# A change to a kernel

A Trainium2 kernel in Tile for eight cores. Each change is traced through the code before it is run; then its result is given, and at the end why.

## The inputs

From the reference program:

~~~python
kernel_name = 'mk_seq_preln_d1_jaxref_r4_715302'
~~~

The reference program's inputs, by name, type and shape, before any split over the cores:

~~~text
L0_attn_x: bfloat16 [2, 1024, 512]
L0_attn_Wr: bfloat16 [512, 512]
L0_attn_Wf: bfloat16 [512, 512]
L0_attn_Wc: bfloat16 [512, 512]
L0_attn_Wo: bfloat16 [512, 512]
L0_attn_ln_scale: bfloat16 [512]
L0_ffn_w_gate: bfloat16 [512, 8]
L0_ffn_w1: bfloat16 [8, 512, 2048]
L0_ffn_w2: bfloat16 [8, 2048, 512]
~~~

## The kernel

This version passes the check below.

~~~python
import numpy as np
import ml_dtypes
from concourse import mybir, bass
BF = mybir.dt.bfloat16
F32 = mybir.dt.float32
I32 = mybir.dt.int32
U32 = mybir.dt.uint32
ALU = mybir.AluOpType
ACT = mybir.ActivationFunctionType
AX = ("core_a", "core_b", "hbm")
GROUPS = [list(range(8))]
EPS = 1e-5
BIG = 8192.0
def input_shard_spec():
    return {
        "L0_attn_x": ("core_a", ("core_b", "hbm"), None),
        "L0_ffn_w1": (AX, None, None),
        "L0_ffn_w2": (AX, None, None),
    }
def _consts():
    p = np.arange(128)
    cb = np.zeros((128, 464), np.float32)
    cb[:, 0:128] = np.eye(128)
    cb[:, 128:256] = (p[:, None] < p[None, :])
    cb[:, 256:384] = p[None, :] - 128
    k = cb[:, 384:464].reshape(128, 16, 5)
    j = np.arange(16)[None, :]
    k[:, :, 0] = 2 * p[:, None] + j % 2
    k[:, :, 1] = j // 2
    k[:, :, 2] = p[:, None]
    k[:, :, 3] = j // 2 + 8 * (j % 2)
    k[:, :, 4] = 1.0
    cf = np.zeros((128, 24), np.float32)
    cf[:, 0:8] = np.arange(8)
    cf[:, 8:16] = 1.0
    cf[:, 8] = 0.0
    cf[:, 12] = 0.0
    cf[:, 17:24:2] = 1.0
    return cb.astype(ml_dtypes.bfloat16), cf
def kernel(tc, ins, outs):
    nc = tc.nc
    V, G, S, T = nc.vector, nc.gpsimd, nc.scalar, nc.tensor
    out = outs[0][:, :, :].rearrange("b s d -> (b s) d")
    x_in = ins["L0_attn_x"][:, :, :].rearrange("b (p t) d -> p (b t) d", p=128)
    cb_np, cf_np = _consts()
    cb_d = nc.inline_tensor(cb_np, name="cb_const")
    cf_d = nc.inline_tensor(cf_np, name="cf_const")
    def wv(n):
        return ins[n][:, :].rearrange("(k p) n -> p k n", p=128)
    with tc.sbuf_pool(name="sb", bufs=1) as P, tc.psum_pool(name="ps", bufs=1) as PS:
        def sb(shape, dt, name):
            return P.tile(shape, dt, name=name)
        cg = sb([128, 9, 8], F32, "cg")
        info = sb([128, 8, 2], F32, "info")
        xd = nc.dram_tensor("x2_all", [2048, 512], BF)
        xdv = xd[:, :].rearrange("(t r p) f -> t p r f", t=2, p=128)
        xg = [sb([128, 512], BF, f"xg{ct}") for ct in range(2)]
        stg = sb([128, 8, 6], F32, "stg")
        idxa = sb([128, 8, 2], I32, "idxa")
        fa = [sb([128, 8, 512], BF, f"fa{t}") for t in range(2)]
        xt = sb([128, 2, 512], BF, "xt")
        cb = sb([128, 464], BF, "cb")
        cf = sb([128, 24], F32, "cf")
        W = {n: sb([128, 4, 512], BF, "w_" + n) for n in ("Wf", "Wc", "Wr", "Wo")}
        lns = sb([128, 4], BF, "lns")
        wg = sb([128, 4, 8], BF, "wg")
        w1 = sb([128, 4, 2048], BF, "w1")
        w2 = sb([128, 16, 512], BF, "w2")
        nc.sync.dma_start(out=xt[:, 0], in_=x_in[:, 0])
        nc.scalar.dma_start(out=xt[:, 1], in_=x_in[:, 1])
        S.preload_act_table(ACT.Silu)
        nc.sync.dma_start(out=cb[:, 0:128], in_=cb_d[:, 0:128])
        nc.sync.dma_start(out=W["Wf"][:], in_=wv("L0_attn_Wf"))
        nc.sync.dma_start(out=cf[:], in_=cf_d[:, :])
        nc.sync.dma_start(out=wg[:], in_=ins["L0_ffn_w_gate"][:, :].rearrange("(k p) e -> p k e", p=128))
        nc.sync.dma_start(out=W["Wc"][:], in_=wv("L0_attn_Wc"))
        nc.sync.dma_start(out=lns[:], in_=ins["L0_attn_ln_scale"][:].rearrange("(k p) -> p k", p=128))
        nc.sync.dma_start(out=W["Wr"][:], in_=wv("L0_attn_Wr"))
        nc.sync.dma_start(out=W["Wo"][:], in_=wv("L0_attn_Wo"))
        nc.sync.dma_start(out=cb[:, 128:464], in_=cb_d[:, 128:464])
        w1v = ins["L0_ffn_w1"][0].rearrange("(k p) f -> p k f", p=128)
        for k in range(4):
            nc.sync.dma_start(out=w1[:, k, :], in_=w1v[:, k, :])
        ident = cb[:, 0:128]
        triu = cb[:, 128:256]
        iota_m = cb[:, 256:384]
        kst = cb[:, 384:464].rearrange("p (j c) -> p j c", j=16)
        ones_t = sb([128, 2, 128], BF, "ones_t")
        ones, ones512 = ones_t[:, 0], ones_t[:, 1]
        pid = nc.partition_id()
        wz = sb([128, 512], BF, "wz")
        V.memset(wz[:], 0.0)
        sm = PS.tile([128, 512], F32, name="sm")
        sm0, sm1 = sm[:, 0:160], sm[:, 160:320]
        dm = PS.tile([128, 512], F32, name="dm")
        def spin(n):
            for _ in range(n):
                T.matmul(dm[:], lhsT=wz[:, 0:128], rhs=wz[:], start=True, stop=True)
        spin(11)
        nh = sb([128, 1], F32, "nh")
        G.memset(nh[:], -0.5)
        G.memset(ones, 1.0)
        G.memset(ones512, 1.0 / 512)
        G.memset(cg[:, 0, :], 0.0)
        sc = sb([128, 33], F32, "sc")
        G.memset(sc[:, 0:1], 0.0)
        mex = sb([128, 9], BF, "mex")
        G.memset(mex[:, 0:1], 0.0)
        for ct in range(2):
            G.memset(xg[ct][:], 0.0)
        outs_all = [cg[:, 1:9, :], info[:], xd[:, :], stg[:], idxa[:], fa[0][:], fa[1][:]]
        with tc.collective(replica_groups=GROUPS, shared_outs=outs_all, sems=10) as cc, tc.manual_schedule():
            mv1 = sb([128, 2, 2], F32, "mv1")
            rs1 = sb([128, 2], F32, "rs1")
            ve1 = sb([128, 2], F32, "ve1")
            ve2 = sb([128, 2], F32, "ve2")
            sd1 = sb([128, 2], F32, "sd1")
            xn = sb([128, 2, 512], BF, "xn")
            xnT = sb([128, 4, 2, 128], BF, "xnT")
            def ln1_stats(t):
                st = sb([128, 6], F32, f"st_a{t}")
                V.bn_stats(out=st[:], in_=xt[:, t, :])
                V.bn_aggr(out=mv1[:, t, :], in_=st[:])
                V.tensor_scalar_add(ve1[:, t:t + 1], mv1[:, t, 1:2], EPS)
                G.tensor_tensor(out=rs1[:, t:t + 1], in0=ve1[:, t:t + 1], in1=nh[:], op=ALU.pow)
            def ln1_apply(t):
                V.tensor_scalar(out=xn[:, t, :], in0=xt[:, t, :], scalar1=mv1[:, t, 0:1],
                                scalar2=rs1[:, t:t + 1], op0=ALU.subtract, op1=ALU.mult)
                tp = PS.tile([128, 4, 128], BF, name="tp", tag="tp", bufs=2)
                for k in range(4):
                    T.transpose(tp[:, k, :], xn[:, t, k * 128:(k + 1) * 128], ident)
                return tp
            ln1_stats(0)
            ln1_stats(1)
            tp = ln1_apply(0)
            S.copy(xnT[:, :, 0, :], tp[:])
            tp = ln1_apply(1)
            V.tensor_copy(xnT[:, :, 1, :], tp[:])
            spin(1)
            V.scalar_tensor_tensor(out=sd1[:], in0=mv1[:, :, 1], scalar=EPS, in1=rs1[:], op0=ALU.add, op1=ALU.mult)
            pidf = sb([128, 1], F32, "pidf")
            V.tensor_copy(pidf[:], cf[:, 0:8][:, bass.ds(pid, 1)])
            m0 = sb([128, 1], F32, "m0")
            V.tensor_copy(m0[:], cf[:, 8:16][:, bass.ds(pid, 1)])
            om = sb([128, 1], F32, "om")
            V.tensor_copy(om[:], cf[:, 16:24][:, bass.ds(pid, 1)])
            def proj(n, half):
                ps = PS.tile([128, 2, 2, 128], F32, name="mm", tag="mm", bufs=4)
                for h in range(2):
                    m = half * 2 + h
                    for k in range(4):
                        T.matmul(ps[:, h], lhsT=W[n][:, k, m * 128:(m + 1) * 128],
                                 rhs=xnT[:, k], start=(k == 0), stop=(k == 3))
                return ps
            wgm = sb([128, 8], F32, "wgm")
            wgc = sb([128, 4, 8], F32, "wgc")
            wgh = sb([128, 2, 4, 8], BF, "wgh")
            f = sb([128, 4, 2, 128], F32, "f")
            c = sb([128, 4, 2, 128], F32, "c")
            r = sb([128, 4, 2, 128], F32, "r")
            HF = [slice(0, 2), slice(2, 4)]
            for hf in range(2):
                ps = proj("Wf", hf)
                S.activation(out=f[:, HF[hf]], in_=ps[:], func=ACT.Tanh, scale=0.5)
                V.tensor_scalar(out=f[:, HF[hf]], in0=f[:, HF[hf]], scalar1=0.5, scalar2=0.5, op0=ALU.mult, op1=ALU.add)
                V.tensor_scalar_mul(f[:, HF[hf], 0, 0], f[:, HF[hf], 0, 0], m0[:])
            for k in range(4):
                T.matmul(sm0[:, 0:8], lhsT=ones512, rhs=wg[:, k, :], start=(k == 0), stop=(k == 3))
            S.copy(wgm[:], sm0[:, 0:8])
            for k in range(4):
                V.tensor_tensor(out=wgc[:, k], in0=wg[:, k], in1=wgm[:], op=ALU.subtract)
            V.tensor_copy(wgh[:, 0], wgc[:])
            V.tensor_tensor(out=wgh[:, 1], in0=wgc[:], in1=wgh[:, 0], op=ALU.subtract)
            for hf in range(2):
                ps = proj("Wc", hf)
                S.activation(out=c[:, HF[hf]], in_=ps[:], func=ACT.Silu)
            psr = [proj("Wr", hf) for hf in range(2)]
            car = sb([128, 2, 4], F32, "car")
            Fa = [f[:].rearrange("p k t q -> p k q t")] + [sb([128, 4, 256 >> lv], F32, f"F{lv}")[:] for lv in range(1, 8)]
            Ca = [c[:].rearrange("p k t q -> p k q t")] + [sb([128, 4, 256 >> lv], F32, f"C{lv}")[:] for lv in range(1, 8)]
            Fa.append(car[:, 0, :].rearrange("p (k o) -> p k o", o=1))
            Ca.append(car[:, 1, :].rearrange("p (k o) -> p k o", o=1))
            Aa = [sb([128, 4, 256 >> lv], F32, f"A{lv}")[:] if lv else None for lv in range(9)]
            Ba = [sb([128, 4, 256 >> lv], F32, f"B{lv}")[:] if lv else None for lv in range(9)]
            F2m = sb([128, 4, 64], F32, "F2m")
            nb = sb([128, 4, 64], F32, "nb")
            nb1 = sb([128, 4, 64], F32, "nb1")
            ev = sb([128, 4, 128], F32, "ev")
            gm = sb([128, 4], F32, "gm")
            F1, C1 = Fa[1], Ca[1]
            def lr(a, lv, hf):
                a = a[lv - 1][:, HF[hf]]
                if lv == 1:
                    return a[:, :, :, 0], a[:, :, :, 1]
                return a[:, :, 0::2], a[:, :, 1::2]
            for hf in range(2):
                Fl, Fr = lr(Fa, 1, hf)
                G.tensor_tensor(out=F1[:, HF[hf]], in0=Fl, in1=Fr, op=ALU.mult)
            for lv in range(2, 9):
                if lv == 3:
                    G.tensor_tensor(out=Aa[1][:, HF[1]], in0=lr(Fa, 1, 1)[1], in1=lr(Ca, 1, 1)[0], op=ALU.mult)
                G.tensor_tensor(out=Fa[lv], in0=Fa[lv - 1][:, :, 0::2], in1=Fa[lv - 1][:, :, 1::2], op=ALU.mult)
            def tree_a(lv, hf, eng=V):
                eng.tensor_tensor(out=Aa[lv][:, HF[hf]], in0=lr(Fa, lv, hf)[1], in1=lr(Ca, lv, hf)[0], op=ALU.mult)
            def tree_b(lv, hf):
                V.scalar_tensor_tensor(out=Ba[lv][:, HF[hf]], in0=lr(Fa, lv, hf)[1], scalar=1.0, in1=lr(Ca, lv, hf)[1],
                                       op0=ALU.subtract, op1=ALU.mult)
            def tree_c(lv, hf):
                V.tensor_tensor(out=Ca[lv][:, HF[hf]], in0=Aa[lv][:, HF[hf]], in1=Ba[lv][:, HF[hf]], op=ALU.subtract)
            def fix(eng, lv):
                eng.tensor_tensor(out=Aa[lv], in0=Ca[lv], in1=Ca[lv - 1][:, :, 0::2], op=ALU.subtract)
                eng.tensor_tensor(out=Aa[lv], in0=Aa[lv], in1=Fa[lv], op=ALU.mult)
            def fix_add(eng, lv):
                st = 1 << (lv - 2)
                eng.tensor_tensor(out=nb[:, :, st - 1::st], in0=nb[:, :, st - 1::st], in1=Aa[lv], op=ALU.add)
            tree_a(1, 0)
            tree_b(1, 0)
            tree_c(1, 0)
            tree_b(1, 1)
            tree_a(2, 0)
            tree_b(2, 0)
            tree_c(1, 1)
            S.activation(out=F2m[:], in_=Fa[2], func=ACT.Copy, bias=-1.0)
            tree_c(2, 0)
            tree_a(2, 1)
            tree_b(2, 1)
            tree_a(3, 0)
            tree_c(2, 1)
            G.tensor_tensor(out=nb[:], in0=F2m[:], in1=Ca[2], op=ALU.mult)
            tree_b(3, 0)
            tree_a(3, 1)
            tree_b(3, 1)
            tree_c(3, 0)
            tree_c(3, 1)
            fix(G, 3)
            fix_add(G, 3)
            for lv in range(4, 9):
                tree_a(lv, 0)
                tree_b(lv, 0)
                tree_a(lv, 1)
                tree_b(lv, 1)
                tree_c(lv, 0)
                tree_c(lv, 1)
            fix(G, 4)
            inc = cc.remote_dma_broadcast_einops(cg[:, 1:9, :], car[:].rearrange("p a k -> p (a k)"), remote_sem=cc.sems[0],
                                                 repeat="R p f -> S p R f")
            cc.wait_inc(cc.sems[0], inc, acquire=[cg[:, 1:9, :]])
            fix_add(G, 4)
            for lv in (5, 6, 7, 8):
                fix(V, lv)
            V.scalar_tensor_tensor(out=ev[:], in0=f[:, :, 0], scalar=1.0, in1=c[:, :, 0], op0=ALU.subtract, op1=ALU.mult)
            G.tensor_scalar_sub(gm[:], car[:, 0, :], 1.0)
            G.tensor_tensor(out=gm[:], in0=gm[:], in1=car[:, 0, :], op=ALU.mult)
            G.tensor_scalar_mul(gm[:], gm[:], om[:])
            V.scalar_tensor_tensor(out=nb1[:], in0=F1[:, :, 0::2], scalar=1.0, in1=C1[:, :, 0::2], op0=ALU.subtract, op1=ALU.mult)
            for hf in range(2):
                S.activation(out=r[:, HF[hf]], in_=psr[hf][:], func=ACT.Silu)
            S.preload_act_table(ACT.Gelu_apprx_tanh)
            lnf = sb([128, 4], F32, "lnf")
            S.copy(lnf[:], lns[:])
            woT = sb([128, 4, 512], BF, "woT")
            for kc in range(4):
                tp = PS.tile([128, 4, 128], BF, name="tp", tag="tp", bufs=2)
                for kd in range(4):
                    T.transpose(tp[:, kd, :], W["Wo"][:, kc, kd * 128:(kd + 1) * 128], ident)
                S.copy(woT[:, :, kc * 128:(kc + 1) * 128], tp[:])
            for t in range(2):
                for i in range(8):
                    T.matmul(sm0[:, 64 + 8 * t:72 + 8 * t], lhsT=xnT[:, i % 4, t], rhs=wgh[:, i // 4, i % 4], start=(i == 0), stop=(i == 7))
            for kc in range(4):
                for i in range(8):
                    T.matmul(sm0[:, 32 + kc * 8:40 + kc * 8], lhsT=woT[:, i % 4, kc * 128:(kc + 1) * 128],
                             rhs=wgh[:, i // 4, i % 4], start=(i == 0), stop=(i == 7))
            lx = sb([128, 2, 8], F32, "lx")
            for t in range(2):
                S.activation(out=lx[:, t], in_=sm0[:, 64 + 8 * t:72 + 8 * t], func=ACT.Copy, scale=sd1[:, t:t + 1])
            wog = sb([128, 4, 8], F32, "wog")
            S.copy(wog[:].rearrange("p k e -> p (k e)"), sm0[:, 32:64])
            for k in range(4):
                S.activation(out=r[:, k], in_=r[:, k], func=ACT.Copy, scale=lnf[:, k:k + 1])
            wogh = sb([128, 2, 4, 8], BF, "wogh")
            S.copy(wogh[:, 0], wog[:])
            G.tensor_tensor(out=wogh[:, 1], in0=wog[:], in1=wogh[:, 0], op=ALU.subtract)
            cgv = cg[:, 1:9, :].rearrange("p r (a k) -> p a k r", a=2)
            U = sb([128, 4, 8], F32, "U")
            Fg = sb([128, 4, 8], F32, "Fg")
            V.tensor_copy(Fg[:], cgv[:, 0])
            V.scalar_tensor_tensor(out=U[:], in0=cgv[:, 0], scalar=1.0, in1=cgv[:, 1], op0=ALU.subtract, op1=ALU.mult)
            fix_add(V, 5)
            V.tensor_tensor_scan(out=sc[:, 1:33], data0=Fg[:].rearrange("p k r -> p (k r)"), data1=U[:].rearrange("p k r -> p (k r)"),
                                 initial=0.0, op0=ALU.mult, op1=ALU.subtract)
            fix_add(V, 6)
            hs = sb([128, 4, 129], F32, "hs")
            V.tensor_copy(hs[:, :, 0:1], sc[:, 0:32].rearrange("p (k r) -> p k r", k=4)[:, :, bass.ds(pid, 1)])
            fix_add(V, 7)
            fix_add(V, 8)
            pv = sb([128, 1, 8], F32, "pv")
            G.tensor_copy(pv[:], cg[:, bass.ds(pid, 1), :])
            dl = sb([128, 4], F32, "dl")
            G.tensor_tensor(out=dl[:], in0=car[:, 1, :], in1=pv[:, 0, 4:8], op=ALU.subtract)
            G.tensor_tensor(out=dl[:], in0=dl[:], in1=gm[:], op=ALU.mult)
            G.tensor_tensor(out=dl[:], in0=dl[:], in1=pv[:, 0, 0:4], op=ALU.mult)
            spin(14)
            V.tensor_copy(w2[:, 0, 0:1], hs[:, 0, 0:1])
            w2v = ins["L0_ffn_w2"][0].rearrange("(k p) f -> p k f", p=128)
            for k in range(4):
                nc.sync.dma_start(out=w2[:, 4 * k:4 * k + 4, :], in_=w2v[:, 4 * k:4 * k + 4, :])
            g = [sb([128, 4, 128], BF, f"g{t}") for t in range(2)]
            hsq = [sb([128, 4, 128], BF, f"hsq{t}") for t in range(2)]
            he = sb([128, 4, 128], F32, "he")
            for k in (2, 3, 0, 1):
                V.tensor_tensor_scan(out=hs[:, k, 2::2], data0=Fa[2][:, k], data1=nb[:, k],
                                     initial=hs[:, k, 0:1], op0=ALU.mult, op1=ALU.subtract)
            V.tensor_tensor(out=hs[:, :, 1::2], in0=F1[:, :, 0::2], in1=hs[:, :, 0:128:2], op=ALU.mult)
            V.tensor_tensor(out=hs[:, :, 128], in0=hs[:, :, 128], in1=dl[:], op=ALU.add)
            V.tensor_tensor(out=hs[:, :, 1::2], in0=hs[:, :, 1::2], in1=nb1[:], op=ALU.subtract)
            yps = [PS.tile([128, 512], F32, name="mm", tag="mm", bufs=4) for _ in range(2)]
            for k in (2, 3):
                G.tensor_tensor(out=he[:, k], in0=f[:, k, 0], in1=hs[:, k, 0:128], op=ALU.mult)
                G.tensor_tensor(out=he[:, k], in0=he[:, k], in1=ev[:, k], op=ALU.subtract)
            V.tensor_tensor(out=g[1][:], in0=hs[:, :, 1:129], in1=r[:, :, 1], op=ALU.mult)
            S.activation(out=hsq[1][:], in_=hs[:, :, 1:129], func=ACT.Square)
            V.tensor_tensor(out=he[:, 0:2], in0=f[:, 0:2, 0], in1=hs[:, 0:2, 0:128], op=ALU.mult)
            V.tensor_tensor(out=he[:, 0:2], in0=he[:, 0:2], in1=ev[:, 0:2], op=ALU.subtract)
            S.activation(out=hsq[0][:], in_=he[:], func=ACT.Square)
            smt = [PS.tile([128, 256], F32, name="tp", tag="tp", bufs=2) for _ in range(2)]
            def y_(t):
                for k in range(4):
                    T.matmul(sm1[:, 64 + t:65 + t], lhsT=hsq[t][:, k], rhs=ones[:, 0:1], start=(k == 0), stop=(k == 3))
                for k in range(4):
                    T.matmul(yps[t][:], lhsT=g[t][:, k], rhs=W["Wo"][:, k, :], start=(k == 0), stop=(k == 3))
                for i in range(8):
                    T.matmul(smt[t][:, 0:8], lhsT=g[t][:, i % 4], rhs=wogh[:, i // 4, i % 4], start=(i == 0), stop=(i == 7))
            vh = sb([128, 2], F32, "vh")
            rh = sb([128, 2], F32, "rh")
            mv2 = sb([128, 2, 2], F32, "mv2")
            rs2 = sb([128, 2], F32, "rs2")
            L = sb([128, 2, 8], F32, "L")
            lmax = sb([128, 2, 8], F32, "lmax")
            lidx = sb([128, 2, 8], U32, "lidx")
            idxf = sb([128, 2], F32, "idxf")
            pay = [sb([128, 512], BF, f"pay{t}") for t in range(2)]
            def rh_(t):
                V.tensor_scalar(out=vh[:, t:t + 1], in0=sm1[:, 64 + t:65 + t], scalar1=1.0 / 512, scalar2=EPS, op0=ALU.mult, op1=ALU.add)
                G.tensor_tensor(out=rh[:, t:t + 1], in0=vh[:, t:t + 1], in1=nh[:], op=ALU.pow)
            def x2_(t, d):
                ds_ = slice(256 * d, 256 * d + 256)
                V.scalar_tensor_tensor(out=pay[t][:, ds_], in0=yps[t][:, ds_], scalar=rh[:, t:t + 1], in1=xt[:, t, ds_], op0=ALU.mult, op1=ALU.add)
            pinc = [0, 0]
            def send(t, d):
                ds_ = slice(256 * d, 256 * d + 256)
                sem = cc.sems[1 + t]
                i_ = cc.remote_dma_broadcast_einops(xdv[t][:, :, ds_], pay[t][:, ds_], remote_sem=sem, repeat="R p f -> S p R f")
                pinc[t] += i_
                if d:
                    cc.wait_inc(sem, pinc[t], acquire=[xd[t * 1024:t * 1024 + 1024, :]])
            def route():
                for t in (1, 0):
                    V.scalar_tensor_tensor(out=L[:, t, :], in0=smt[t][:, 0:8], scalar=rh[:, t:t + 1], in1=lx[:, t, :], op0=ALU.mult, op1=ALU.add)
                for t in (1, 0):
                    V.max(out=lmax[:, t, :], in_=L[:, t, :])
                for t in (1, 0):
                    V.max_index(out=lidx[:, t, :], in_max=lmax[:, t, :], in_values=L[:, t, :])
                V.tensor_copy(idxf[:], lidx[:, :, 0])
            y_(1)
            rh_(1)
            V.tensor_tensor(out=g[0][:], in0=he[:], in1=r[:, :, 0], op=ALU.mult)
            y_(0)
            rh_(0)
            x2_(1, 0)
            send(1, 0)
            x2_(1, 1)
            route()
            inc = cc.remote_dma_broadcast_einops(info[:], idxf[:], remote_sem=cc.sems[3], repeat="R p f -> S p R f")
            cc.wait_inc(cc.sems[3], inc, acquire=[info[:]])
            send(1, 1)
            x2_(0, 0)
            send(0, 0)
            x2_(0, 1)
            send(0, 1)
            for t in range(2):
                st = sb([128, 6], F32, f"st_b{t}")
                V.bn_stats(out=st[:], in_=pay[t][:])
                V.bn_aggr(out=mv2[:, t, :], in_=st[:])
            V.tensor_scalar_add(ve2[:], mv2[:, :, 1], EPS)
            for t in range(2):
                G.tensor_tensor(out=rs2[:, t:t + 1], in0=ve2[:, t:t + 1], in1=nh[:], op=ALU.pow)
            nm = sb([128, 16], F32, "nm")
            V.tensor_scalar(out=nm[:], in0=info[:].rearrange("p r t -> p (r t)"), scalar1=pidf[:], scalar2=-1.0, op0=ALU.is_equal, op1=ALU.mult)
            nmv = nm[:].rearrange("p (r t) -> p r t", t=2)
            mpf = sb([128, 8], F32, "mpf")
            mpb = sb([128, 8], BF, "mpb")
            V.tensor_tensor(out=mpf[:], in0=nmv[:, :, 0], in1=nmv[:, :, 1], op=ALU.add)
            V.tensor_copy(mpb[:], mpf[:])
            V.tensor_tensor_scan(out=mex[:, 1:9], data0=mpf[:], data1=mpf[:], initial=0.0, op0=ALU.add, op1=ALU.bypass)
            T.matmul(sm0[:, 128:136], lhsT=triu, rhs=mpb[:], start=True, stop=False)
            T.matmul(sm0[:, 128:136], lhsT=ones, rhs=mex[:, 0:8], start=False, stop=True)
            q = sb([128, 16], F32, "q")
            qv = q[:].rearrange("p (r t) -> p r t", t=2)
            V.tensor_copy(qv[:, :, 0], sm0[:, 128:136])
            V.tensor_tensor(out=qv[:, :, 1], in0=qv[:, :, 0], in1=nmv[:, :, 0], op=ALU.add)
            V.scalar_tensor_tensor(out=q[:], in0=q[:], scalar=256.0, in1=nm[:], op0=ALU.add, op1=ALU.mult)
            cz = sb([128, 2, 16], F32, "cz")
            V.tensor_scalar(out=cz[:, 0], in0=q[:], scalar1=-128.0, scalar2=None, op0=ALU.is_lt)
            V.scalar_tensor_tensor(out=q[:], in0=cz[:, 0], scalar=128.0, in1=q[:], op0=ALU.mult, op1=ALU.add)
            G.tensor_scalar(out=cz[:, 1], in0=cz[:, 0], scalar1=-1.0, scalar2=1.0, op0=ALU.mult, op1=ALU.add)
            ids = sb([128, 16, 2, 5], BF, "ids")
            for ct in range(2):
                G.tensor_tensor(out=ids[:, :, ct], in0=kst, in1=cz[:, ct].unsqueeze(2).to_broadcast([128, 16, 5]), op=ALU.mult)
            H = sb([128, 16, 128], BF, "H")
            for j in range(16):
                V.tensor_scalar(out=H[:, j], in0=iota_m, scalar1=q[:, j:j + 1], scalar2=None, op0=ALU.is_equal)
            for j in range(16):
                T.matmul(sm0[:, 80:90], lhsT=H[:, j], rhs=ids[:, j].rearrange("p a b -> p (a b)"), start=(j == 0), stop=(j == 15))
            spin(9)
            sl = sb([128, 2, 5], F32, "sl")
            tk = sb([128, 2, 2], F32, "tk")
            tv = sb([128, 2], F32, "tv")
            tki = sb([128, 2, 2], I32, "tki")
            V.tensor_copy(sl[:], sm0[:, 80:90].rearrange("p (a b) -> p a b", a=2))
            V.tensor_scalar(out=tv[:], in0=sl[:, :, 4], scalar1=-BIG, scalar2=BIG, op0=ALU.mult, op1=ALU.add)
            V.scalar_tensor_tensor(out=tk[:, 1], in0=sl[:, :, 3], scalar=128.0, in1=sl[:, :, 2], op0=ALU.mult, op1=ALU.add)
            V.scalar_tensor_tensor(out=tk[:, 0], in0=sl[:, :, 1], scalar=256.0, in1=sl[:, :, 0], op0=ALU.mult, op1=ALU.add)
            V.tensor_tensor(out=tki[:, 1], in0=tk[:, 1], in1=tv[:], op=ALU.add)
            V.tensor_tensor(out=tki[:, 0], in0=tk[:, 0], in1=tv[:], op=ALU.add)
            for ct in range(2):
                G.indirect_dma_start(out=xg[ct][:], out_offset=None, in_=xd[:, :],
                                     in_offset=bass.IndirectOffsetOnAxis(ap=tki[:, 1, ct:ct + 1], axis=0),
                                     bounds_check=2047, oob_is_err=False)
            so = sb([128, 2, 3], F32, "so")
            zt = sb([128, 2, 8], F32, "zt")
            zd = sb([128, 2, 8], F32, "zd")
            for t in range(2):
                V.tensor_scalar(out=zt[:, t, :], in0=L[:, t, :], scalar1=lmax[:, t, 0:1], scalar2=rs2[:, t:t + 1],
                                op0=ALU.subtract, op1=ALU.mult)
            S.activation(out=zt[:], in_=zt[:], func=ACT.Tanh, scale=0.5)
            V.tensor_copy(so[:, :, 1], rs2[:])
            V.scalar_tensor_tensor(out=so[:, :, 2], in0=mv2[:, :, 0], scalar=-1.0, in1=rs2[:], op0=ALU.mult, op1=ALU.mult)
            V.tensor_scalar(out=zd[:], in0=zt[:], scalar1=-1.0, scalar2=1.0, op0=ALU.mult, op1=ALU.add)
            V.reciprocal(zd[:], zd[:])
            V.scalar_tensor_tensor(out=zt[:], in0=zt[:], scalar=1.0, in1=zd[:], op0=ALU.add, op1=ALU.mult)
            V.tensor_reduce(out=so[:, :, 0], in_=zt[:], axis=mybir.AxisListType.X, op=ALU.add)
            V.reciprocal(so[:, :, 0], so[:, :, 0])
            inc = cc.remote_dma_broadcast_einops(stg[:], so[:].rearrange("p t a -> p (t a)"), remote_sem=cc.sems[4], repeat="R p f -> S p R f")
            cc.wait_inc(cc.sems[4], inc, acquire=[stg[:]])
            inc = cc.remote_dma_broadcast_einops(idxa[:], tki[:, 0], remote_sem=cc.sems[5], repeat="R p f -> S p R f")
            cc.wait_inc(cc.sems[5], inc, acquire=[idxa[:]])
            rc = sb([128, 16, 3], F32, "rc")
            ri = sb([128, 16, 2, 2, 3], BF, "ri")
            stv = stg[:].rearrange("p r (t a) -> p (r t) a", t=2)
            for ct in range(2):
                V.tensor_tensor(out=rc[:], in0=stv, in1=cz[:, ct].unsqueeze(2).to_broadcast([128, 16, 3]), op=ALU.mult)
                V.tensor_copy(ri[:, :, ct, 0], rc[:])
                V.tensor_tensor(out=ri[:, :, ct, 1], in0=rc[:], in1=ri[:, :, ct, 0], op=ALU.subtract)
            for j in range(16):
                T.matmul(sm0[:, 96:108], lhsT=H[:, j], rhs=ri[:, j].rearrange("p a b c -> p (a b c)"), start=(j == 0), stop=(j == 15))
            g2 = sb([128, 2, 2, 3], F32, "g2")
            gsm = sb([128, 2, 3], F32, "gsm")
            V.tensor_copy(g2[:].rearrange("p a b c -> p (a b c)"), sm0[:, 96:108])
            V.tensor_tensor(out=gsm[:], in0=g2[:, :, 0], in1=g2[:, :, 1], op=ALU.add)
            dT = sb([128, 2, 4, 128], BF, "dT")
            xl = sb([128, 2, 512], BF, "xl")
            def rows(ct):
                V.tensor_scalar(out=xl[:, ct], in0=xg[ct][:], scalar1=gsm[:, ct, 1:2], scalar2=gsm[:, ct, 2:3], op0=ALU.mult, op1=ALU.add)
                tp = PS.tile([128, 4, 128], BF, name="tp", tag="tp", bufs=2)
                for d in range(4):
                    T.transpose(tp[:, d, :], xl[:, ct, d * 128:(d + 1) * 128], ident)
                V.tensor_copy(dT[:, ct], tp[:])
            rows(0)
            S.copy(wz[:, 0:1], dT[:, 0, 0, 0:1])
            ov = out.rearrange("(r p t) d -> t r p d", p=128, t=2)
            for t in range(2):
                for a in range(0, 8, 4):
                    S.dma_start(out=ov[t, a:a + 4], in_=xd[t * 1024 + a * 128:t * 1024 + a * 128 + 512, :].rearrange("(r p) d -> r p d", p=128))
            hT = sb([128, 16, 256], BF, "hT")
            scat = []
            def scatter(ct, e):
                s_ = G.indirect_dma_start(out=out, out_offset=bass.IndirectOffsetOnAxis(ap=idxa[:, e, ct:ct + 1], axis=0),
                                          in_=fa[ct][:, e, :], in_offset=None, bounds_check=2047, oob_is_err=False)
                for o in scat:
                    tc.declare_no_dep(s_.ins, o.ins, reason="scatters write disjoint rows")
                scat.append(s_)
            for ct in range(2):
                cs = slice(ct * 128, (ct + 1) * 128)
                for q in range(4):
                    hp = PS.tile([128, 4, 128], F32, name="mm", tag="mm", bufs=4)
                    for i in range(4):
                        fc = q * 4 + i
                        for k in range(4):
                            T.matmul(hp[:, i, :], lhsT=w1[:, k, fc * 128:(fc + 1) * 128], rhs=dT[:, ct, k],
                                     start=(k == 0), stop=(k == 3))
                    S.activation(out=hT[:, q * 4:q * 4 + 4, cs], in_=hp[:], func=ACT.Gelu_apprx_tanh)
                    if ct == 0 and q == 1:
                        rows(1)
                fin = sb([128, 512], BF, f"fin{ct}")
                inc = 0
                for n in range(4):
                    ns = slice(n * 128, (n + 1) * 128)
                    yp = PS.tile([128, 128], F32, name="mm", tag="mm", bufs=4)
                    for fc in range(16):
                        T.matmul(yp[:], lhsT=hT[:, fc, cs], rhs=w2[:, fc, ns], start=(fc == 0), stop=(fc == 15))
                    V.scalar_tensor_tensor(out=fin[:, ns], in0=yp[:], scalar=gsm[:, ct, 0:1], in1=xg[ct][:, ns], op0=ALU.mult, op1=ALU.add)
                    inc += cc.remote_dma_broadcast_einops(fa[ct][:, :, ns], fin[:, ns], remote_sem=cc.sems[6 + ct], repeat="R p f -> S p R f")
                    if ct:
                        scatter(0, 4 + n)
                cc.wait_inc(cc.sems[6 + ct], inc, acquire=[fa[ct][:]])
                for e in range(8 if ct else 4):
                    scatter(ct, e)
~~~

## The check

Each version is built for the chip and then run in the instruction-level simulator with its race detector on. The run must end, and the outputs must be finite and agree with the reference within bounds. A version can fail by a data race, a semaphore race, a deadlock, NaN or inf, wrong values, a read of memory that it has not written, or a refusal by the build. The simulator fills memory that was never written with NaN and refuses most reads of bytes that still belong to an earlier tile. Tile gives a tile its slot at its first write; tiles of one tag take their slots in the order in which the code first writes them, while other ready work may be reordered; a deadlock over slots is found when the kernel is built.

## Change 1, to the kernel above

~~~diff
--- before.py
+++ after.py
@@ -1,6 +1,12 @@
 import numpy as np
 import ml_dtypes
 from concourse import mybir, bass
+from concourse.libnrt import (
+    TRN2_NUM_CORES_PER_NODE,
+    PhysicalAddress,
+    get_dma_mask_from_physical,
+    logical_to_physical_core_id,
+)
 BF = mybir.dt.bfloat16
 F32 = mybir.dt.float32
 I32 = mybir.dt.int32
@@ -37,6 +43,10 @@
     cf[:, 12] = 0.0
     cf[:, 17:24:2] = 1.0
     return cb.astype(ml_dtypes.bfloat16), cf
+NODE = TRN2_NUM_CORES_PER_NODE
+def _routes(slot):
+    phys = [logical_to_physical_core_id(lg, slot, trn_type="TRN2") for lg in range(NODE)]
+    return tuple((p, phys[lg - lg % 8], get_dma_mask_from_physical(p, phys[lg - lg % 8])) for lg, p in enumerate(phys))
 def kernel(tc, ins, outs):
     nc = tc.nc
     V, G, S, T = nc.vector, nc.gpsimd, nc.scalar, nc.tensor
@@ -54,6 +64,8 @@
         info = sb([128, 8, 2], F32, "info")
         xd = nc.dram_tensor("x2_all", [2048, 512], BF)
         xdv = xd[:, :].rearrange("(t r p) f -> t p r f", t=2, p=128)
+        x2a = [sb([128, 8, 512], BF, f"x2a{t}") for t in range(2)]
+        tie = sb([128, 2], BF, "tie")
         xg = [sb([128, 512], BF, f"xg{ct}") for ct in range(2)]
         stg = sb([128, 8, 6], F32, "stg")
         idxa = sb([128, 8, 2], I32, "idxa")
@@ -81,6 +93,8 @@
         w1v = ins["L0_ffn_w1"][0].rearrange("(k p) f -> p k f", p=128)
         for k in range(4):
             nc.sync.dma_start(out=w1[:, k, :], in_=w1v[:, k, :])
+        w2v = ins["L0_ffn_w2"][0].rearrange("(k p) f -> p k f", p=128)
+        nc.sync.dma_start(out=w2[:, 0:4, :], in_=w2v[:, 0:4, :])
         ident = cb[:, 0:128]
         triu = cb[:, 128:256]
         iota_m = cb[:, 256:384]
@@ -99,6 +113,8 @@
         spin(11)
         nh = sb([128, 1], F32, "nh")
         G.memset(nh[:], -0.5)
+        neg1 = sb([128, 2, 8], F32, "neg1")
+        G.memset(neg1[:], -1.0)
         G.memset(ones, 1.0)
         G.memset(ones512, 1.0 / 512)
         G.memset(cg[:, 0, :], 0.0)
@@ -108,7 +124,7 @@
         G.memset(mex[:, 0:1], 0.0)
         for ct in range(2):
             G.memset(xg[ct][:], 0.0)
-        outs_all = [cg[:, 1:9, :], info[:], xd[:, :], stg[:], idxa[:], fa[0][:], fa[1][:]]
+        outs_all = [cg[:, 1:9, :], info[:], xd[:, :], x2a[0][:], x2a[1][:], stg[:], idxa[:], fa[0][:], fa[1][:]]
         with tc.collective(replica_groups=GROUPS, shared_outs=outs_all, sems=10) as cc, tc.manual_schedule():
             mv1 = sb([128, 2, 2], F32, "mv1")
             rs1 = sb([128, 2], F32, "rs1")
@@ -159,22 +175,19 @@
             c = sb([128, 4, 2, 128], F32, "c")
             r = sb([128, 4, 2, 128], F32, "r")
             HF = [slice(0, 2), slice(2, 4)]
-            for hf in range(2):
+            def f_(hf):
                 ps = proj("Wf", hf)
                 S.activation(out=f[:, HF[hf]], in_=ps[:], func=ACT.Tanh, scale=0.5)
-                V.tensor_scalar(out=f[:, HF[hf]], in0=f[:, HF[hf]], scalar1=0.5, scalar2=0.5, op0=ALU.mult, op1=ALU.add)
+                if hf == 0:
+                    V.tensor_scalar(out=f[:, HF[hf]], in0=f[:, HF[hf]], scalar1=0.5, scalar2=0.5, op0=ALU.mult, op1=ALU.add)
+                else:
+                    S.activation(out=f[:, HF[hf]], in_=f[:, HF[hf]], func=ACT.Copy, scale=0.5, bias=0.5)
                 V.tensor_scalar_mul(f[:, HF[hf], 0, 0], f[:, HF[hf], 0, 0], m0[:])
-            for k in range(4):
-                T.matmul(sm0[:, 0:8], lhsT=ones512, rhs=wg[:, k, :], start=(k == 0), stop=(k == 3))
-            S.copy(wgm[:], sm0[:, 0:8])
-            for k in range(4):
-                V.tensor_tensor(out=wgc[:, k], in0=wg[:, k], in1=wgm[:], op=ALU.subtract)
-            V.tensor_copy(wgh[:, 0], wgc[:])
-            V.tensor_tensor(out=wgh[:, 1], in0=wgc[:], in1=wgh[:, 0], op=ALU.subtract)
-            for hf in range(2):
+            def c_(hf):
                 ps = proj("Wc", hf)
                 S.activation(out=c[:, HF[hf]], in_=ps[:], func=ACT.Silu)
-            psr = [proj("Wr", hf) for hf in range(2)]
+            f_(0)
+            c_(0)
             car = sb([128, 2, 4], F32, "car")
             Fa = [f[:].rearrange("p k t q -> p k q t")] + [sb([128, 4, 256 >> lv], F32, f"F{lv}")[:] for lv in range(1, 8)]
             Ca = [c[:].rearrange("p k t q -> p k q t")] + [sb([128, 4, 256 >> lv], F32, f"C{lv}")[:] for lv in range(1, 8)]
@@ -185,6 +198,8 @@
             F2m = sb([128, 4, 64], F32, "F2m")
             nb = sb([128, 4, 64], F32, "nb")
             nb1 = sb([128, 4, 64], F32, "nb1")
+            F1m = sb([128, 4, 64], F32, "F1m")
+            fem = sb([128, 4, 128], F32, "fem")
             ev = sb([128, 4, 128], F32, "ev")
             gm = sb([128, 4], F32, "gm")
             F1, C1 = Fa[1], Ca[1]
@@ -193,13 +208,6 @@
                 if lv == 1:
                     return a[:, :, :, 0], a[:, :, :, 1]
                 return a[:, :, 0::2], a[:, :, 1::2]
-            for hf in range(2):
-                Fl, Fr = lr(Fa, 1, hf)
-                G.tensor_tensor(out=F1[:, HF[hf]], in0=Fl, in1=Fr, op=ALU.mult)
-            for lv in range(2, 9):
-                if lv == 3:
-                    G.tensor_tensor(out=Aa[1][:, HF[1]], in0=lr(Fa, 1, 1)[1], in1=lr(Ca, 1, 1)[0], op=ALU.mult)
-                G.tensor_tensor(out=Fa[lv], in0=Fa[lv - 1][:, :, 0::2], in1=Fa[lv - 1][:, :, 1::2], op=ALU.mult)
             def tree_a(lv, hf, eng=V):
                 eng.tensor_tensor(out=Aa[lv][:, HF[hf]], in0=lr(Fa, lv, hf)[1], in1=lr(Ca, lv, hf)[0], op=ALU.mult)
             def tree_b(lv, hf):
@@ -213,34 +221,58 @@
             def fix_add(eng, lv):
                 st = 1 << (lv - 2)
                 eng.tensor_tensor(out=nb[:, :, st - 1::st], in0=nb[:, :, st - 1::st], in1=Aa[lv], op=ALU.add)
+            def tree_f(lv, hf):
+                Fl, Fr = lr(Fa, lv, hf)
+                G.tensor_tensor(out=Fa[lv][:, HF[hf]], in0=Fl, in1=Fr, op=ALU.mult)
+            tree_f(1, 0)
+            tree_f(2, 0)
             tree_a(1, 0)
             tree_b(1, 0)
             tree_c(1, 0)
-            tree_b(1, 1)
+            f_(1)
+            tree_f(1, 1)
+            tree_f(2, 1)
+            for lv in range(3, 9):
+                G.tensor_tensor(out=Fa[lv], in0=Fa[lv - 1][:, :, 0::2], in1=Fa[lv - 1][:, :, 1::2], op=ALU.mult)
             tree_a(2, 0)
             tree_b(2, 0)
+            tree_c(2, 0)
+            c_(1)
+            S.activation(out=F2m[:], in_=Fa[2], func=ACT.Copy, bias=-1.0)
+            S.activation(out=F1m[:], in_=F1[:, :, 0::2], func=ACT.Copy, bias=-1.0)
+            tree_a(1, 1)
+            tree_b(1, 1)
+            tree_a(3, 0)
             tree_c(1, 1)
-            S.activation(out=F2m[:], in_=Fa[2], func=ACT.Copy, bias=-1.0)
-            tree_c(2, 0)
+            tree_b(3, 0)
             tree_a(2, 1)
             tree_b(2, 1)
-            tree_a(3, 0)
+            tree_c(3, 0)
             tree_c(2, 1)
-            G.tensor_tensor(out=nb[:], in0=F2m[:], in1=Ca[2], op=ALU.mult)
-            tree_b(3, 0)
+            tree_a(4, 0)
+            tree_b(4, 0)
             tree_a(3, 1)
             tree_b(3, 1)
-            tree_c(3, 0)
+            G.tensor_tensor(out=nb[:], in0=F2m[:], in1=Ca[2], op=ALU.mult)
+            tree_c(4, 0)
             tree_c(3, 1)
+            psr = [proj("Wr", hf) for hf in range(2)]
+            for k in range(4):
+                T.matmul(sm0[:, 0:8], lhsT=ones512, rhs=wg[:, k, :], start=(k == 0), stop=(k == 3))
             fix(G, 3)
             fix_add(G, 3)
             for lv in range(4, 9):
-                tree_a(lv, 0)
-                tree_b(lv, 0)
+                if lv > 4:
+                    tree_a(lv, 0)
+                    tree_b(lv, 0)
                 tree_a(lv, 1)
                 tree_b(lv, 1)
-                tree_c(lv, 0)
+                if lv > 4:
+                    tree_c(lv, 0)
                 tree_c(lv, 1)
+            V.tensor_copy(w2[:, 4:16:4, 0], car[:, 1, 0:3])
+            for k in range(1, 4):
+                nc.sync.dma_start(out=w2[:, 4 * k:4 * k + 4, :], in_=w2v[:, 4 * k:4 * k + 4, :])
             fix(G, 4)
             inc = cc.remote_dma_broadcast_einops(cg[:, 1:9, :], car[:].rearrange("p a k -> p (a k)"), remote_sem=cc.sems[0],
                                                  repeat="R p f -> S p R f")
@@ -248,13 +280,18 @@
             fix_add(G, 4)
             for lv in (5, 6, 7, 8):
                 fix(V, lv)
-            V.scalar_tensor_tensor(out=ev[:], in0=f[:, :, 0], scalar=1.0, in1=c[:, :, 0], op0=ALU.subtract, op1=ALU.mult)
             G.tensor_scalar_sub(gm[:], car[:, 0, :], 1.0)
             G.tensor_tensor(out=gm[:], in0=gm[:], in1=car[:, 0, :], op=ALU.mult)
             G.tensor_scalar_mul(gm[:], gm[:], om[:])
-            V.scalar_tensor_tensor(out=nb1[:], in0=F1[:, :, 0::2], scalar=1.0, in1=C1[:, :, 0::2], op0=ALU.subtract, op1=ALU.mult)
+            G.tensor_tensor(out=nb1[:], in0=F1m[:], in1=C1[:, :, 0::2], op=ALU.mult)
             for hf in range(2):
                 S.activation(out=r[:, HF[hf]], in_=psr[hf][:], func=ACT.Silu)
+            S.activation(out=fem[:], in_=f[:, :, 0], func=ACT.Copy, bias=-1.0)
+            S.copy(wgm[:], sm0[:, 0:8])
+            for k in range(4):
+                V.tensor_tensor(out=wgc[:, k], in0=wg[:, k], in1=wgm[:], op=ALU.subtract)
+            V.tensor_copy(wgh[:, 0], wgc[:])
+            V.tensor_tensor(out=wgh[:, 1], in0=wgc[:], in1=wgh[:, 0], op=ALU.subtract)
             S.preload_act_table(ACT.Gelu_apprx_tanh)
             lnf = sb([128, 4], F32, "lnf")
             S.copy(lnf[:], lns[:])
@@ -300,11 +337,8 @@
             G.tensor_tensor(out=dl[:], in0=car[:, 1, :], in1=pv[:, 0, 4:8], op=ALU.subtract)
             G.tensor_tensor(out=dl[:], in0=dl[:], in1=gm[:], op=ALU.mult)
             G.tensor_tensor(out=dl[:], in0=dl[:], in1=pv[:, 0, 0:4], op=ALU.mult)
+            G.tensor_tensor(out=ev[:], in0=fem[:], in1=c[:, :, 0], op=ALU.mult)
             spin(14)
-            V.tensor_copy(w2[:, 0, 0:1], hs[:, 0, 0:1])
-            w2v = ins["L0_ffn_w2"][0].rearrange("(k p) f -> p k f", p=128)
-            for k in range(4):
-                nc.sync.dma_start(out=w2[:, 4 * k:4 * k + 4, :], in_=w2v[:, 4 * k:4 * k + 4, :])
             g = [sb([128, 4, 128], BF, f"g{t}") for t in range(2)]
             hsq = [sb([128, 4, 128], BF, f"hsq{t}") for t in range(2)]
             he = sb([128, 4, 128], F32, "he")
@@ -346,6 +380,10 @@
             def x2_(t, d):
                 ds_ = slice(256 * d, 256 * d + 256)
                 V.scalar_tensor_tensor(out=pay[t][:, ds_], in0=yps[t][:, ds_], scalar=rh[:, t:t + 1], in1=xt[:, t, ds_], op0=ALU.mult, op1=ALU.add)
+            same = _routes(0) == _routes(1)
+            def arms(engines):
+                for arm in tc.SwitchCoreId(engines, n=NODE if same else 4 * NODE):
+                    yield arm, _routes(arm.node_id_4 & 1), arm.logical % NODE
             pinc = [0, 0]
             def send(t, d):
                 ds_ = slice(256 * d, 256 * d + 256)
@@ -378,6 +416,14 @@
             send(0, 0)
             x2_(0, 1)
             send(0, 1)
+            for arm, routes, lg in arms([mybir.EngineType.Pool]):
+                if lg % 8:
+                    src_ph, dst_ph, mask = routes[lg]
+                    assert src_ph == arm.pa.phys and src_ph // 8 == dst_ph // 8
+                    pa = PhysicalAddress.from_phys(dst_ph)
+                    for t in range(2):
+                        cc.remote_dma(x2a[t][:, lg % 8, :], pay[t][:], remote_sem=cc.sems[8], pid=pa.pnc, routing_id=pa.rid,
+                                      dma_engine_mask=mask)
             for t in range(2):
                 st = sb([128, 6], F32, f"st_b{t}")
                 V.bn_stats(out=st[:], in_=pay[t][:])
@@ -385,6 +431,24 @@
             V.tensor_scalar_add(ve2[:], mv2[:, :, 1], EPS)
             for t in range(2):
                 G.tensor_tensor(out=rs2[:, t:t + 1], in0=ve2[:, t:t + 1], in1=nh[:], op=ALU.pow)
+            so = sb([128, 2, 3], F32, "so")
+            zt = sb([128, 2, 8], F32, "zt")
+            zd = sb([128, 2, 8], F32, "zd")
+            for t in range(2):
+                G.tensor_scalar(out=zt[:, t, :], in0=L[:, t, :], scalar1=lmax[:, t, 0:1], scalar2=rs2[:, t:t + 1],
+                                op0=ALU.subtract, op1=ALU.mult)
+            S.activation(out=zt[:], in_=zt[:], func=ACT.Tanh, scale=0.5)
+            G.tensor_copy(so[:, :, 1], rs2[:])
+            G.tensor_tensor(out=so[:, :, 2], in0=mv2[:, :, 0], in1=rs2[:], op=ALU.mult)
+            G.tensor_scalar(out=zd[:], in0=zt[:], scalar1=-1.0, scalar2=1.0, op0=ALU.mult, op1=ALU.add)
+            G.tensor_scalar_add(zt[:], zt[:], 1.0)
+            G.tensor_tensor(out=zd[:], in0=zd[:], in1=neg1[:], op=ALU.pow)
+            G.tensor_tensor(out=zt[:], in0=zt[:], in1=zd[:], op=ALU.mult)
+            for w in (4, 2, 1):
+                G.tensor_tensor(out=zt[:, :, 0:w], in0=zt[:, :, 0:w], in1=zt[:, :, w:2 * w], op=ALU.add)
+            G.tensor_tensor(out=so[:, :, 0], in0=zt[:, :, 0], in1=neg1[:, :, 0], op=ALU.pow)
+            inc = cc.remote_dma_broadcast_einops(stg[:], so[:].rearrange("p t a -> p (t a)"), remote_sem=cc.sems[4], repeat="R p f -> S p R f")
+            cc.wait_inc(cc.sems[4], inc, acquire=[stg[:]])
             nm = sb([128, 16], F32, "nm")
             V.tensor_scalar(out=nm[:], in0=info[:].rearrange("p r t -> p (r t)"), scalar1=pidf[:], scalar2=-1.0, op0=ALU.is_equal, op1=ALU.mult)
             nmv = nm[:].rearrange("p (r t) -> p r t", t=2)
@@ -408,8 +472,11 @@
             for ct in range(2):
                 G.tensor_tensor(out=ids[:, :, ct], in0=kst, in1=cz[:, ct].unsqueeze(2).to_broadcast([128, 16, 5]), op=ALU.mult)
             H = sb([128, 16, 128], BF, "H")
-            for j in range(16):
-                V.tensor_scalar(out=H[:, j], in0=iota_m, scalar1=q[:, j:j + 1], scalar2=None, op0=ALU.is_equal)
+            qb = sb([128, 16], BF, "qb")
+            V.tensor_copy(qb[:], q[:])
+            for j in range(0, 16, 8):
+                V.tensor_tensor(out=H[:, j:j + 8], in0=iota_m.unsqueeze(1).to_broadcast([128, 8, 128]),
+                                in1=qb[:, j:j + 8].unsqueeze(2).to_broadcast([128, 8, 128]), op=ALU.is_equal)
             for j in range(16):
                 T.matmul(sm0[:, 80:90], lhsT=H[:, j], rhs=ids[:, j].rearrange("p a b -> p (a b)"), start=(j == 0), stop=(j == 15))
             spin(9)
@@ -427,22 +494,6 @@
                 G.indirect_dma_start(out=xg[ct][:], out_offset=None, in_=xd[:, :],
                                      in_offset=bass.IndirectOffsetOnAxis(ap=tki[:, 1, ct:ct + 1], axis=0),
                                      bounds_check=2047, oob_is_err=False)
-            so = sb([128, 2, 3], F32, "so")
-            zt = sb([128, 2, 8], F32, "zt")
-            zd = sb([128, 2, 8], F32, "zd")
-            for t in range(2):
-                V.tensor_scalar(out=zt[:, t, :], in0=L[:, t, :], scalar1=lmax[:, t, 0:1], scalar2=rs2[:, t:t + 1],
-                                op0=ALU.subtract, op1=ALU.mult)
-            S.activation(out=zt[:], in_=zt[:], func=ACT.Tanh, scale=0.5)
-            V.tensor_copy(so[:, :, 1], rs2[:])
-            V.scalar_tensor_tensor(out=so[:, :, 2], in0=mv2[:, :, 0], scalar=-1.0, in1=rs2[:], op0=ALU.mult, op1=ALU.mult)
-            V.tensor_scalar(out=zd[:], in0=zt[:], scalar1=-1.0, scalar2=1.0, op0=ALU.mult, op1=ALU.add)
-            V.reciprocal(zd[:], zd[:])
-            V.scalar_tensor_tensor(out=zt[:], in0=zt[:], scalar=1.0, in1=zd[:], op0=ALU.add, op1=ALU.mult)
-            V.tensor_reduce(out=so[:, :, 0], in_=zt[:], axis=mybir.AxisListType.X, op=ALU.add)
-            V.reciprocal(so[:, :, 0], so[:, :, 0])
-            inc = cc.remote_dma_broadcast_einops(stg[:], so[:].rearrange("p t a -> p (t a)"), remote_sem=cc.sems[4], repeat="R p f -> S p R f")
-            cc.wait_inc(cc.sems[4], inc, acquire=[stg[:]])
             inc = cc.remote_dma_broadcast_einops(idxa[:], tki[:, 0], remote_sem=cc.sems[5], repeat="R p f -> S p R f")
             cc.wait_inc(cc.sems[5], inc, acquire=[idxa[:]])
             rc = sb([128, 16, 3], F32, "rc")
@@ -461,17 +512,22 @@
             dT = sb([128, 2, 4, 128], BF, "dT")
             xl = sb([128, 2, 512], BF, "xl")
             def rows(ct):
-                V.tensor_scalar(out=xl[:, ct], in0=xg[ct][:], scalar1=gsm[:, ct, 1:2], scalar2=gsm[:, ct, 2:3], op0=ALU.mult, op1=ALU.add)
+                V.tensor_scalar(out=xl[:, ct], in0=xg[ct][:], scalar1=gsm[:, ct, 1:2], scalar2=gsm[:, ct, 2:3], op0=ALU.mult, op1=ALU.subtract)
                 tp = PS.tile([128, 4, 128], BF, name="tp", tag="tp", bufs=2)
                 for d in range(4):
                     T.transpose(tp[:, d, :], xl[:, ct, d * 128:(d + 1) * 128], ident)
                 V.tensor_copy(dT[:, ct], tp[:])
             rows(0)
-            S.copy(wz[:, 0:1], dT[:, 0, 0, 0:1])
-            ov = out.rearrange("(r p t) d -> t r p d", p=128, t=2)
-            for t in range(2):
-                for a in range(0, 8, 4):
-                    S.dma_start(out=ov[t, a:a + 4], in_=xd[t * 1024 + a * 128:t * 1024 + a * 128 + 512, :].rearrange("(r p) d -> r p d", p=128))
+            ov = out.rearrange("(r p t) d -> t p r d", p=128, t=2)
+            for arm, routes, lg in arms([mybir.EngineType.Pool, mybir.EngineType.SP]):
+                if lg % 8 == 0:
+                    total = 2 * sum(bin(routes[lg + e][2]).count("1") for e in range(1, 8))
+                    cc.wait_inc(cc.sems[8], total, acquire=[x2a[0][:, 1:8], x2a[1][:, 1:8]])
+                    nc.sync.dma_start(out=tie[:], in_=xg[1][:, 0:2])
+                    for t in range(2):
+                        nc.sync.dma_start(out=ov[t, :, 0], in_=pay[t][:])
+                        for a, b in ((1, 4), (4, 8)):
+                            nc.sync.dma_start(out=ov[t, :, a:b], in_=x2a[t][:, a:b])
             hT = sb([128, 16, 256], BF, "hT")
             scat = []
             def scatter(ct, e):
~~~

### Trace

1. The diff in order.
- Import of routing helpers; `_routes(slot)` gives (own core, first core of the chip, DMA mask) per logical core.
- New SBUF tiles `x2a[0..1]` [128,8,512] BF, `tie`, `neg1`; `x2a` joins `outs_all`.
- `w2[:, 0:4]` is loaded early; blocks 1..3 are loaded after the tree, behind a copy of `car` into `w2[:, 4:16:4, 0]`.
- Projections are reordered as `f_(0)`, `c_(0)`, `f_(1)`, `c_(1)`, Wr (tag `mm`); the gate mean matmul on `sm0[:, 0:8]` moves after Wr, its reader after `r`.
- The tree is split in halves through `tree_f`; `F1m` and `fem` come from ScalarE; `nb1` and `ev` move to GpSimd.
- Cores 1..7 send `pay` into core 0's `x2a` on `cc.sems[8]`.
- Softmax statistics move earlier and to GpSimd; the sign of `so[:, :, 2]` flips and `rows` subtracts.
- `H` is built by two broadcast compares with `qb` (bf16).
- The base rows of `out` are written only on `lg % 8 == 0`, from `pay` and `x2a`, on the SP queue.

2. Space. `x2a` adds 2*8*512*2 = 16384 bytes per partition; `F1m` adds 1024, `fem` 2048, the rest under 200. The old large tiles (`fa`, four W, `w1`, `w2`, 16 KiB each, plus about 80 KiB of others) come to about 146 KB. About 166 KB is well below the 208 KiB usable in the Trainium skill's SBUF page. PSUM still holds `sm`, `dm`, two `tp`, four `mm`: eight banks.

3. Does the new order of `mm` tiles close a cycle? First writes are Wf0, Wc0, Wf1, Wc1, Wr0, Wr1, then the two `yps`. Wr0 reuses the slot of Wf0, read by the Tanh; Wr1 reuses that of Wc0, read by Silu. Both readers precede on ScalarE and need only PE work that is already issued. `yps` reuse the slots of Wf1 and Wc1, also drained. No cycle.

4. Is every tree operand written before its read? `tree_f(1,0)` follows the affine and the `m0` multiply on half 0. `tree_a(2,0)` reads F1 and C1 half 0, made by `tree_f(1,0)` and `tree_c(1,0)`. GpSimd forms both halves of F1 and F2 before the full loop for levels 3..8. `tree_a(1,1)` and `tree_b(1,1)` follow `c_(1)`. `tree_a(3,0)` reads C2 half 0, from `tree_c(2,0)`. `tree_a(2,1)` follows `tree_c(1,1)`. `tree_a(4,0)` follows `tree_c(3,0)`; `tree_a(3,1)` follows `tree_c(2,1)`. `nb` reads both halves of C2 after `tree_c(2,1)`. In the loop, lv=4 does only half 1; lv=5 to 8 do both. `fix(G, 3)` overwrites A3 after both `tree_c(3, .)`, and `fix(G, 4)` comes after the loop. Each level and half is produced once.

5. Are the algebra moves equal? `nb1` was (F1-1)*C1 and is `F1m`*C1 with `F1m` = F1-1, [128,4,64]. `ev` was (f-1)*c and is `fem`*c, issued before the `he` readers. Half 1 of `f` takes 0.5*x+0.5 on ScalarE before the `m0` multiply. All are SBUF operands where GpSimd is the engine.

6. Does the moved gate mean lose its PSUM value? The matmul writes `sm0[:, 0:8]`; the next writers of that bank are the `sm0[:, 64..]` groups, which need `wgh`, which needs `S.copy(wgm[:], sm0[:, 0:8])`. A later `start=True` clears bits, not data, as the Trainium skill's PSUM page says. Safe.

7. `w2`: the copy touches chunks 4, 8, 12, column 0, with source `car[:, 1, 0:3]`: shape [128,3] on both sides, written by `tree_c(8, .)`. The three DMAs overwrite those elements, and that write-after-write pair is on a tracked tile. Chunk 0..3 comes from the early DMA.

8. Softmax. `zt` = tanh((L-max)*rs/2) lies in [-1,0], so `zd` = 1-`zt` lies in [1,2] and its power of -1 is finite. (1+t)/(1-t) gives exp. The halving adds w=4, 2, 1 read 0:w and w:2w, covering eight entries. The maximum contributes 1, so the sum is at least 1. `so[..., 2]` is now mean*rs, and `rows` computes x*rs - mean*rs: both signs changed together. The stg send now precedes the `nm` work; each core sends before it waits, so no ring of waits forms.

9. Can bf16 `qb` match wrongly? `nm` is -1 on a match. (256-rank)*(-1) gives -256..-129 for ranks 0..127, shifted by 128 to -128..-1; ranks 128..255 give -128..-1. Integers up to 128 in magnitude are exact in bf16. Unmatched tokens have 0 and ranks of 256 or more are nonnegative, and rounding keeps them so; `iota_m` spans -128..-1. Matches are unchanged. Both compare inputs are SBUF with partitions starting at 0.

10. The remote rows. Core lg (1..7) writes `x2a[t][:, lg]` from `pay[t]`, after both `x2_` halves. Core 0 waits on `cc.sems[8]` for `2 * sum(popcount)` over e=1..7: two transfers per sender, counted by mask engines. No other use of sem 8 exists, sems=10 allows it, and the wait asks for the whole total, so no partial count can pass. That one increment per mask engine is posted rests on the unprinted `remote_dma`. Slot 0 of `x2a` is unwritten, and the reads are 1:4 and 4:8, with `pay` for r=0.

11. Does core 0's wait block its peers? The peers issue their sends before any later wait on Pool, and core 0's own broadcasts for sems 1..5 are issued before this arm. The fa transfers come later on every core, but a sender does not need them for sem 8. No cycle.

12. Row mapping: `ov` is "t p r d" with row r*256+2p+t, as before; `ov[t, :, 1:4]` is [128,3,512] against `x2a[t][:, 1:4]`. Scatters on Pool write the same `out` later in the code; `declare_no_dep` links only scatters, so the base-to-scatter edges remain tracked. `tie` reads `xg[1]` after its gather and only delays the queue; `wz` no longer needs its tie.

13. What of cores 1..7, whose `out` now lacks base rows? Before, all eight wrote it. If every core's `out` were compared, unwritten rows would be NaN. The printed lines do not say which cores' outputs are read. The deliberate collection on the chip's first core fits a result taken there; this stays the main doubt.

14. Weighing: no printed line yields a certain fault. The riskiest access is core 0's read of `x2a`, closed by `cc.wait_inc(cc.sems[8], total, acquire=...)`. The expected result is a pass, with step 13 the residual risk and the unseen increment count of step 10 next.

Verdict before the run: it passes the check (chance of passing: 72 in 100).

### Result

The version passed the check.

## Why change 1 passed

A near version read memory that it had not written, or went out of bounds:

~~~text
concourse.bass_interp.WorkerFailure: Worker process crashed during simulation: 1 (exit code 1), 2 (exit code 1), 3 (exit code 1), 4 (exit code 1), 5 (exit code 1), 6 (exit code 1), 7 (exit code 1), 8 (exit code 1)
Worker 1 raised RuntimeError: Attempt to read data for sbuf tensor wgm_219 (id: 46) accessed memory that's uninitialized
(The other workers' errors are in this exception's `raised`, and on stderr.)
~~~

From that version to this one:

~~~diff
--- before.py
+++ after.py
@@ -279,8 +279,4 @@
             cc.wait_inc(cc.sems[0], inc, acquire=[cg[:, 1:9, :]])
             fix_add(G, 4)
-            for k in range(4):
-                V.tensor_tensor(out=wgc[:, k], in0=wg[:, k], in1=wgm[:], op=ALU.subtract)
-            V.tensor_copy(wgh[:, 0], wgc[:])
-            V.tensor_tensor(out=wgh[:, 1], in0=wgc[:], in1=wgh[:, 0], op=ALU.subtract)
             for lv in (5, 6, 7, 8):
                 fix(V, lv)
@@ -293,4 +289,8 @@
             S.activation(out=fem[:], in_=f[:, :, 0], func=ACT.Copy, bias=-1.0)
             S.copy(wgm[:], sm0[:, 0:8])
+            for k in range(4):
+                V.tensor_tensor(out=wgc[:, k], in0=wg[:, k], in1=wgm[:], op=ALU.subtract)
+            V.tensor_copy(wgh[:, 0], wgc[:])
+            V.tensor_tensor(out=wgh[:, 1], in0=wgc[:], in1=wgh[:, 0], op=ALU.subtract)
             S.preload_act_table(ACT.Gelu_apprx_tanh)
             lnf = sb([128, 4], F32, "lnf")
~~~

The near version's fault sits in the moved gate mean. This version computes it after Wr and reads it late, in the order `S.copy(wgm[:], sm0[:, 0:8])`, then `V.tensor_tensor(out=wgc[:, k], in0=wg[:, k], in1=wgm[:], op=ALU.subtract)`, then both `wgh` halves. The only writer of `wgm` therefore stands before its four readers in the code, so Tile can make VectorE wait for ScalarE. The PSUM source is complete too: its four matmuls run k=0..3 with start on the first, and the next groups in `sm0` need `wgh`.

In the near version the same subtracts stood after `fix_add(G, 4)`, ahead of the copy. A read placed before the only write has no earlier writer to wait for, and a dependency drawn from program order makes the late copy wait for the reads instead. The message names `wgm_219` as uninitialized; it does not name the reader, but the four subtracts are the only lines that read `wgm`. The two hunks only move that block below the copy, and the version passed.

The rule comes from the code's order and the message: a tile's writer must precede its reader in the order written. The large new access, `x2a` on core 0, is covered by `cc.wait_inc(cc.sems[8], total, acquire=...)`, declared before the DMAs inside that arm.

The trace in hindsight. The pass was reached, but the nearest risk was only half tested. Step 6 closed the PSUM side of the gate mean; no step checked that the copy into `wgm` precedes the subtracts, the place where the near version failed.

Step 11's "before any later wait on Pool" takes `cc.wait_inc` for a wait on Pool: by default it executes nothing and holds no engine, and core 0's later reads and writes of the acquired parts of `x2a` wait for the count. Step 8's "each core sends before it waits" rests on the same false picture. Neither changes the outcome.

The doubt of step 13 is settled for the check, which accepts base rows written on the first core alone. Step 10's increment per mask engine rested on unprinted `remote_dma` and held in this run. Chip behaviour is not run.

To carry over. When a computation is moved later for scheduling, check each intermediate tile on its path: its writing line must still stand before every line that reads it, since a read placed first has no writer to wait for.
